# A change to a kernel

A Trainium2 kernel in raw Bass. Each change is traced through the code before it is run; then its result is given, and at the end why.

## The inputs

The reference program's inputs, by name, type and shape:

~~~text
L0_attn_x: float32 [1, 2048, 128]
L0_attn_Wq: float32 [128, 128]
L0_attn_bq: float32 [128]
L0_attn_Wk: float32 [128, 128]
L0_attn_bk: float32 [128]
L0_attn_Wv: float32 [128, 128]
L0_attn_bv: float32 [128]
L0_attn_Wo: float32 [128, 128]
L0_attn_bo: float32 [128]
L0_ffn_router_w: float32 [16, 128]
L0_ffn_gate_up_proj: float32 [16, 128, 256]
L0_ffn_down_proj: float32 [16, 128, 128]
L0_ffn_shared_gate_w: float32 [512, 128]
L0_ffn_shared_up_w: float32 [512, 128]
L0_ffn_shared_down_w: float32 [128, 512]
L0_c: float32 [1, 128]
L0_wmod: float32 [128, 768]
L1_attn_Wk: float32 [128, 16]
L1_attn_Wv: float32 [128, 16]
L1_attn_Wq: float32 [8, 128, 16]
L1_attn_Wp: float32 [128, 128]
L1_attn_bp: float32 [128]
L1_ffn_W_r: float32 [128, 128]
L1_ffn_W_k: float32 [128, 128]
L1_ffn_W_v: float32 [128, 128]
L1_ffn_mu_r: float32 [128]
L1_ffn_mu_k: float32 [128]
L1_c: float32 [1, 128]
L1_wmod: float32 [128, 768]
~~~

## The kernel

This version passes the check below. Parts that the changes do not touch are left out, as marked.

~~~python
import concourse.bass as bass
from concourse import mybir
from contextlib import ExitStack
F32 = mybir.dt.float32
BF16 = mybir.dt.bfloat16
ALU = mybir.AluOpType
ACT = mybir.ActivationFunctionType
AX = mybir.AxisListType
S = 2048
NC_ = 4
CH = 512
EPS = 1e-5
NEG = -1e30
LEAD = 5
NT = 31
PW = 129
U32 = mybir.dt.uint32
I32 = mybir.dt.int32
def adaln_two_layers(nc, A, out):
    ctx = ExitStack()
    with ctx:
# ... lines 22 to 26 left out
        sems, counts = {}, {}
        def sem(name):
            if name not in sems:
                sems[name] = ctx.enter_context(nc.semaphore(name))
                counts[name] = 0
            return sems[name]
        def add(eng, fn, sig=None, after=(), by=1):
            tok = None
            if sig is not None:
                sem(sig)
                counts[sig] += by
                tok = (sig, counts[sig])
            queues[eng].append((fn, sig, by, [t for t in after if t is not None]))
            return tok
        def dma(dst, src, sig, after=(), eng="sp"):
# ... lines 42 to 52 left out
        Qs = sb("Qs", [128, 16, 2 * CH], BF16)
        Q1 = Qs[:, :, :].rearrange("p h n -> p (h n)").rearrange("p (h n) -> p h n", h=8)
        Ks = sb("Ks", [128, 8, S], BF16)
        Va = sb("Va", [128, 16, 16, 32])
        V1 = sb("V1", [128, 16, 32])
        xs = sb("xs", [128, 16, 128])
        hT = sb("hT", [128, 1 + S])
        xh = sb("xh", [128, 8, 128])
        PT = [sb(f"PT{i}", [128, 1024]) for i in range(4)]
# ... lines 62 to 68 left out
        Os = sb("Os", [128, 2, CH])
        rl = sb("rl", [128, 16, 16])
        vw = sb("vw", [128, 2, 4, 128])
        vwT = sb("vwT", [128, 2, CH])
# ... lines 73 to 87 left out
        XP = sb("XP", [128, 16, PW])
        OH = sb("OH", [128, 16, 16])
        OHb = sb("OHb", [128, 16, 16], BF16)
        Ub = sb("Ub", [128, 128], BF16)
        onesb = sb("onesb", [128, 128], BF16)
        LT = sb("LT", [128, 16, 16])
        iti = sb("iti", [128, 33], I32)
        itf = sb("itf", [128, 33])
# ... lines 96 to 98 left out
        sgT, suT = sb("sgT", [128, CH]), sb("suT", [128, CH])
        sdT = sb("sdT", [128, 4, 128])
# ... lines 101 to 104 left out
        mur, muk, omr, omk = (sb(n, [128, 1]) for n in ("mur", "muk", "omr", "omk"))
        desc = sb("desc", [128, 16])
# ... lines 107 to 115 left out
        lg, eq, wv_ = (rt[:, 4 * i:4 * i + 4, :] for i in range(3))
        lm = sb("lm", [128, 16])
        wm = sb("wm", [128, 4])
        At = [pb("At0", [128, 1024]), pb("At1", [128, 1024])]
        Sb = [pb("Sb0", [128, CH]), pb("Sb1", [128, CH])]
        Ob = pb("Ob", [128, CH])
        Mb = pb("Mb", [128, CH])
# ... lines 123 to 130 left out
        lx = [dma(xs[:, 0:4, :], xd[:, 0:4, :], "ld_x0")]
# ... lines 132 to 142 left out
        dma(wm_sb[0][:, 256:768], A["L0_wmod"][:, 256:768], "ld_wm")
        lw = dma(wm_sb[1][:, 0:768], A["L1_wmod"], "ld_wm")
        def load_rest():
            for dst, src in ((woT[:, :], A["L0_attn_Wo"]),
                             (boB[:, :], A["L0_attn_bo"].partition_broadcast(128)),
                             (bpB[:, :], A["L1_attn_bp"].partition_broadcast(128)),
                             (rwT[:, :], A["L0_ffn_router_w"]),
                             (sgT[:, :], A["L0_ffn_shared_gate_w"]), (suT[:, :], A["L0_ffn_shared_up_w"]),
                             (sdT[:, :, :], A["L0_ffn_shared_down_w"].rearrange("(b f) h -> f b h", f=128)),
                             (wk1[:, :], A["L1_attn_Wk"]), (wv1[:, :], A["L1_attn_Wv"]),
                             (wq1[:, :], A["L1_attn_Wq"].rearrange("c d q -> c (d q)")),
                             (wp1[:, :], A["L1_attn_Wp"]),
                             (wr[:, :], A["L1_ffn_W_r"]), (wkk[:, :], A["L1_ffn_W_k"]), (wvv[:, :], A["L1_ffn_W_v"]),
                             (mur[:, :], col(A["L1_ffn_mu_r"])), (muk[:, :], col(A["L1_ffn_mu_k"]))):
                t = dma(dst, src, "ld_w1")
            return t
        free = {k: None for k in ("M", "O", "S0", "S1", "A0", "A1")}
        t_mh = add("po", lambda e: e.memset(mh[:, :], -0.5), "c1")
        c0 = add("po", lambda e: e.memset(idf[:, :], 0.0), "c0")
        t_id = add("po", lambda e: e.affine_select(out=idf[:, :], in_=idf[:, :], compare_op=ALU.not_equal, fill=1.0,
                                                   base=0, pattern=[[-1, 128]], channel_multiplier=1), "c1", [c0])
        t_one = add("po", lambda e: e.memset(hT[:, 0:1], 0.0), "c1")
        c2 = add("dv", lambda e: e.memset(onesf[:, :], 1.0), "c2")
        t_qz = [add("dv", lambda e: e.memset(Qs[:, :, 0:CH].bitcast(F32), 0.0), "c2")]
        t_va = [add("po", lambda e: e.memset(Va[:, 0:4, :, :], 1.0), "c4")]
        def more_constants():
            add("po", lambda e: e.memset(mq[:, :], 0.0), "c0")
            c0 = add("po", lambda e: e.memset(mk[:, :], 0.0), "c0")
            add("po", lambda e: e.affine_select(out=mq[:, :], in_=mq[:, :], compare_op=ALU.is_ge, fill=NEG,
                                                base=0, pattern=[[-1, 128]], channel_multiplier=1), "c1", [c0])
            add("po", lambda e: e.affine_select(out=mk[:, :], in_=mk[:, :], compare_op=ALU.is_ge, fill=NEG,
                                                base=0, pattern=[[1, 128]], channel_multiplier=-1), "c1")
            add("po", lambda e: e.iota(iti[:, 0:32], [[1, 32]], base=0, channel_multiplier=0), "c5")
            add("po", lambda e: e.iota(iti[:, 32:33], [[1, 1]], base=0, channel_multiplier=1), "c5")
            add("po", lambda e: e.memset(Ub[:, :], 1.0), "c5")
            add("po", lambda e: e.memset(onesb[:, :], 1.0), "c5")
            c5 = add("po", lambda e: e.memset(XP[:, 0, :], 0.0), "c5")
# ... lines 180 to 193 stand in the diff
            return add("dv", lambda e: e.tensor_tensor(cs[:, :], cc[:, :], csg[:, :], ALU.mult), "dv_set", [t, lc])
        def mod_columns(items, ready):
            for i, k in items:
                j = (0, 1, 3, 4)[k]
                tm = add("pe", lambda e, i=i, j=j, k=k: e.matmul(Mb[:, 4 * i + k:4 * i + k + 1],
                         wm_sb[i][:, 128 * j:128 * j + 128], cs[:, i:i + 1], start=True, stop=True),
                         "pe_set", [ready, tcs, free["M"]])
            for i in range(2):
# ... lines 202 to 205 left out
                t = add("dv", lambda e, i=i, o=o, ks=ks: e.tensor_copy(mc[:, i, ks[0]:ks[-1] + 1], Mb[:, o:o + len(ks)]), "dv_set", [tm])
                t = add("dv", lambda e, i=i, ks=ks: e.tensor_scalar(mc[:, i, ks[0] + 1:ks[-1] + 1:2], mc[:, i, ks[0] + 1:ks[-1] + 1:2],
                                                                    1.0, None, ALU.add), "dv_set", [t])
                free["M"] = t
                for k in ks:
                    tmc[i, k] = t
        def gates():
            for i in range(2):
                t = add("dv", lambda e, i=i: e.tensor_scalar(cb[:, i, :], onesf[:, :], cs[:, i:i + 1], None, ALU.mult),
                        "dv_set", [tcs, c2])
            for i in range(2):
                for k, j in enumerate((2, 5)):
                    g = 2 * i + k
                    tm = add("pe", lambda e, i=i, j=j, g=g: e.matmul(Mb[:, 128 * g:128 * g + 128],
                             cb[:, i, :], wm_sb[i][:, 128 * j:128 * j + 128], start=True, stop=True), "pe_set", [t, lw, free["M"]])
            Mv = Mb[:, :].rearrange("p (g n) -> p g n", g=4)
            add("dv", lambda e: e.tensor_scalar(gt[:, 0, :, :], Mv, 0.0, 2.0, ALU.is_ge, ALU.mult), "dv_set", [tm])
            gf = gB[:, :, :].rearrange("p g n -> p (g n)")
            t2 = add("dv", lambda e: e.tensor_copy(gf, Mb[:, :]), "dv_set")
            free["M"] = t2
            t2 = add("dv", lambda e: e.scalar_tensor_tensor(PT[2][:, CH:], gf, -1.0, gf, ALU.mult, ALU.max), "dv_set", [t2])
            t2 = add("dv", lambda e: e.tensor_scalar(PT[2][:, CH:], PT[2][:, CH:], 0.25, None, ALU.max), "dv_set", [t2])
            return add("dv", lambda e: e.scalar_tensor_tensor(gf, PT[2][:, 0:CH], -1.0, PT[2][:, CH:], ALU.add, ALU.mult), "dv_set", [t2])
        def scale_w(w, g):
            return add("po", lambda e: e.tensor_tensor(w[:, :], w[:, :], gB[:, g, :], ALU.mult), "po_set", [tg, l1])
        xh_tok = [None, None]
        ln_tok = {}
        def ln_a(c, x_ready, xt=None):
            own = xt is None
            xh_free = xh_tok[c % 2] if own else t_zx
            if xt is None:
                xt = lambda t: xh[:, t % 8, :]
            for t_ in range(4 * c, 4 * c + 4):
                a = add("dv", lambda e, t_=t_: e.bn_stats(st[:, t_, :], xs[:, t_, :]), "dv_ln", [x_ready])
            for t_ in range(4 * c, 4 * c + 4):
                a = add("dv", lambda e, t_=t_: e.bn_aggr(mv[:, t_, :], st[:, t_, :]), "dv_ln", [a])
            cs_ = slice(4 * c, 4 * c + 4)
            b = add("po", lambda e: e.tensor_scalar(ve[:, cs_], mv[:, cs_, 1], EPS, None, ALU.add), "po_ln", [a])
            b = add("po", lambda e: e.tensor_tensor(rs[:, cs_], ve[:, cs_], mh[:, :], ALU.pow), "po_ln", [b, t_mh])
            ln_tok[c] = (b, xh_free, xt, own)
        def ln_n(c):
            b, xh_free, xt, own = ln_tok[c]
            for t_ in range(4 * c, 4 * c + 4):
                d = add("dv", lambda e, t_=t_: e.tensor_scalar(xt(t_), xs[:, t_, :], mv[:, t_, 0:1], rs[:, t_:t_ + 1],
                                                               ALU.subtract, ALU.mult), "dv_xh", [b, xh_free])
            ln_tok[c] = (d, xt, own)
        def ln_b(c, layer, second, bank, bkey, hT_free):
            d, xt, own = ln_tok[c]
            k = 2 if second else 0
            for j in range(4):
                p = add("pe", lambda e, j=j: e.transpose(bank[:, 128 * j:128 * j + 128], xt(4 * c + j), idf[:, :]),
                        "pe_ln", [d, free[bkey], t_id])
            f = add("ac", lambda e: e.activation(hT[:, 1 + CH * c:1 + CH * c + CH], bank, ACT.Identity,
# ... lines 259 to 264 left out
        def hc(c, a=0, b=CH):
            return hT[:, 1 + CH * c + a:1 + CH * c + b]
        split_state = {"n": 0, "wr": [[], []]}
        def split(bank, bkey, ready, rows, bias, scale, place, sub="po"):
            n = split_state["n"]
            split_state["n"] += 1
            s = n % 2
            prev = split_state["wr"][s]
            f = qf[0:rows, s, :]
            if bias is None:
                a = add("ac", lambda e: e.activation(f, bank[0:rows, :], ACT.Copy, scale=scale), "ac_sp", [ready] + prev)
            else:
                a = add("ac", lambda e: e.activation(f, bank[0:rows, :], ACT.Identity, bias=bias, scale=scale), "ac_sp",
                        [ready, tbq] + prev)
            free[bkey] = a
# ... lines 280 to 286 stand in the diff
        RUNS = {"q": ((0, 3, 0), (3, 2, 1), (5, 1, 2)), "k": ((0, 3, 0), (3, 2, 0), (5, 1, 0))}
        def store_rows(kind, scr, parts, sig, tok):
            rows, _, n = parts.shape
            for j, k, p0 in RUNS[kind]:
                src = parts[:, p0:p0 + k, :] if kind == "k" else parts[:, p0:p0 + 1, :].to_broadcast([rows, k, n])
                t = dma(scr[j:j + k].rearrange("s p n -> p s n"), src, sig, [tok])
            return t
        t_q, t_k, t_v, hts = [], [], [], []
        def slab0(which, c, parts, tok):
            cols = slice(CH * c, CH * c + CH) if which == "k" else slice(CH * (c % 2), CH * (c % 2) + CH)
            scr = scratch[which][:, :, CH * c:CH * c + CH]
            tw = store_rows(which, scr, parts, f"sw{which}{c}", tok)
            for par in range(2):
                slab = Ks[48 * par:48 * par + 48, :, cols] if which == "k" else Qs[48 * par:48 * par + 48, par:16:2, cols]
# ... lines 301 to 304 left out
        def project_k(c, bank, key):
            p = add("pe", lambda e: e.matmul(bank[:, :], wkT[:, :], hc(c), start=True, stop=True), "pe_pr", [hts[c][0], free[key], l0])
            t_k.append(split(bank, key, p, 128, bk[:, :], 1.0, lambda parts, g: slab0("k", c, parts, g), "dv")[1])
        def project_q(c, bank=Mb, key="M", sub="po"):
            p = add("pe", lambda e: e.matmul(bank[:, :], wqT[:, :], hc(c), start=True, stop=True), "pe_pr", [hts[c][0], free[key], l0])
            t_q.append(split(bank, key, p, 128, bqs[:, :], 8.0 ** -0.5, lambda parts, g: slab0("q", c, parts, g), sub)[1])
        def project_v(c):
            for j in range(4):
                p = add("pe", lambda e, j=j: e.matmul(Ob[:, 128 * j:128 * j + 128], hc(c, 128 * j, 128 * j + 128), wvT[:, :],
                                                      start=True, stop=True), "pe_pr", [free["O"], hts[c][0], lv])
            for j in range(4):
                t = add("dv", lambda e, j=j: e.tensor_tensor(
                    Va[:, 4 * c + j, :, 0:8], Ob[:, 128 * j:128 * j + 128].rearrange("p (h d) -> p h d", d=8),
                    bvB[:, :].rearrange("p (h d) -> p h d", d=8), ALU.add), "dv_v", [p, t_va[c], lv])
            free["O"] = t
            t_v.append(t)
        def turn0(c):
            hts.append(ln_b(c, 0, False, At[c % 2][:, 0:CH], f"A{c % 2}", None))
        def output_bias0(c):
            return add("po", lambda e: e.tensor_tensor(xs[:, 4 * c:4 * c + 4, :], xs[:, 4 * c:4 * c + 4, :],
                       boB[:, :].unsqueeze(1).to_broadcast([128, 4, 128]), ALU.add), "po_xb", [hts[c][1], t_dn])
        def attention(L, units, smm, stmm, vmm, width, dcols, d_ready, shift_dst, wout, t_wout, x_ready, s_ready, st_ready,
                      before=(), hooks=(), on_chunk=None):
# ... lines 328 to 337 left out
            def at(step, fn):
                later.setdefault(step, []).append(fn)
# ... lines 340 to 351 left out
                free[f"S{b}"] = add("dv", lambda e: e.tensor_reduce(mx[:, u, 4 * qt + h4, kb:kb + 1], Sb[b][:, 0:n], AX.X, ALU.max),
                               f"at_mx", [p])
# ... lines 354 to 356 left out
                    a = add("dv", lambda e: e.tensor_reduce(nm[:, u, :], mx[:, u, :, 0:nk], AX.X, ALU.max, negate=True),
                            f"at_nm", [free[f"S{b}"]])
# ... lines 359 to 361 left out
                    a = add("po", lambda e: e.tensor_copy(z[:, :, 0], nv), f"at_n3", [a])
                    a = add("po", lambda e: e.tensor_tensor(rv, nv, z[:, :, 0], ALU.subtract), f"at_n3", [a])
                    a = add("po", lambda e: e.tensor_copy(z[:, :, 1], rv), f"at_n3", [a])
                    t_n3 = add("po", lambda e: e.tensor_tensor(z[:, :, 2], rv, z[:, :, 1], ALU.subtract), f"at_n3", [a])
# ... lines 366 to 393 left out
            def emit_pv(j, pair):
# ... lines 395 to 399 left out
                for i in range(2):
                    g = 2 * pair + i
                    p = add("pe", lambda e, g=g, i=i: e.matmul(Ob[32 * g:32 * g + 32, lo:CH], vmm(u, kt, g),
                            PT[slot][:, CH * i + lo:CH * i + CH], start=(kt == 0), stop=True,
                            skip_group_check=(kt > 0), tile_position=(0, 32 * g)), f"at_pv", [ex_tok[(j, pair)], free["O"], d_ready(u, kt)])
# ... lines 405 to 407 left out
            def finish(u, j, p):
# ... lines 409 to 413 left out
                def turn():
# ... lines 415 to 422 left out
                        w = add("dv", lambda e, qt=qt: e.tensor_tensor(
                            vw[:, c % 2, qt, 4 * dcols * quad:4 * dcols * quad + 4 * dcols].rearrange("p (g d) -> p g d", d=dcols),
                            Mq[:, 4 * qt:4 * qt + 4, 0:dcols],
                            rl[:, u, 4 * qt:4 * qt + 4].unsqueeze(2).to_broadcast([128, 4, dcols]), ALU.mult),
                            f"at_vw", [r, vw_tok[c % 2]])
                    free["M"] = w
                    if quad == nq - 1:
# ... lines 430 to 438 left out
                        def project(a):
# ... lines 440 to 444 left out
                            xv = xs[:, 4 * c:4 * c + 4, :]
                            x = add("dv", lambda e: e.tensor_tensor(xv, xv, Mb[:, :].rearrange("p (t n) -> p t n", t=4), ALU.add),
                                    f"at_x", [p, ("po_xb", counts["po_xb"])])
# ... lines 448 to 454 left out
            now = [-2]
# ... lines 456 to 494 left out
            while later:
                now[0] += 1
# ... lines 497 to 504 left out
        def s0(u, _):
# ... lines 506 to 508 left out
            for qt, kb in order:
                for h4 in range(4):
                    hd = 4 * quad + h4
                    q0 = CH * (c % 2) + 128 * qt
                    r.append((qt, h4, kb, [((0, CH), Qs[0:96, hd, q0:q0 + 128], Ks[0:96, hd // 2, CH * kb:CH * kb + CH], True, True)]))
            return r
        def st0(u, kt, pair):
            c, quad = units0[u]
            q0 = CH * (c % 2)
            return 0, [((CH * i, CH * i + CH), Ks[0:99, (4 * quad + 2 * pair + i) // 2, 128 * kt:128 * kt + 128],
                        Qs[0:99, 4 * quad + 2 * pair + i, q0:q0 + CH], True, True) for i in range(2)]
        def sh0(u, h4):
            c, quad = units0[u]
            return Qs[96:99, 4 * quad + h4, CH * (c % 2):CH * (c % 2) + CH]
        R = {}
        def route(c, bank, key):
            ts = slice(4 * c, 4 * c + 4)
            R[c] = ln_b(c, 0, True, bank[:, :], key, hts[c][0])
            for j in range(4):
                p = add("pe", lambda e, j=j: e.matmul(bank[:, 16 * j:16 * j + 16], hc(c, 128 * j, 128 * j + 128), rwT[:, :],
                                                      start=True, stop=True), "ff_lg", [R[c][0], free[key], l1])
            a = add("dv", lambda e: e.tensor_copy(lg, bank[:, 0:64].rearrange("p (t n) -> p t n", t=4)), "ff_r", [p])
            free[key] = a
# ... lines 532 to 538 stand in the diff
        def next_q(c, x, p, at, now):
            if c + 2 < 4:
# ... lines 541 to 604 stand in the diff
        for t in range(15):
# ... lines 606 to 613 stand in the diff
            v = Kf[:, K0:K0 + n]
            K0 += n
            return v
        cmp_ = kv(256).rearrange("p (n k) -> p n k", n=16)
        tot, til, sta, end, s128 = (kv(16) for _ in range(5))
        post = kv(256).rearrange("p (t n) -> p t n", t=16)
# ... lines 620 to 627 stand in the diff
        a = add("dv", lambda e: e.tensor_reduce(sta, cmp_, AX.X, ALU.add), "ff_p", [a])
        add("dv", lambda e: e.tensor_tensor(end, sta, til, ALU.add), "ff_p", [a])
        a = add("dv", lambda e: e.tensor_scalar(s128, sta, 128.0, None, ALU.mult), "ff_p")
        t_end = a
        a = add("dv", lambda e: e.tensor_tensor(post, Mb[:, 0:256].rearrange("p (t n) -> p t n", t=16), sq(s128.unsqueeze(1)),
                                                ALU.add), "ff_p", [a])
        free["M"] = a
        a = add("dv", lambda e: e.tensor_tensor(post, post, OH[:, :, :], ALU.mult), "ff_p", [a])
        a = add("dv", lambda e: e.tensor_reduce(posf, post, AX.X, ALU.add), "ff_p", [a])
        t_pos = add("dv", lambda e: e.tensor_copy(posu[:, :], posf), "ff_p", [a])
        t_sc = add("ac", lambda e: e.activation(XP[:, :, 128], lm[:, :], ACT.Sigmoid), "ff_sc", [R["oh"], t_zx])
        a = add("dv", lambda e: e.tensor_tensor(cm2, end.unsqueeze(1).to_broadcast([128, NT, 16]),
                                                itf[:, 0:NT].unsqueeze(2).to_broadcast([128, NT, 16]), ALU.is_le), "ff_p", [t_end])
        a = add("dv", lambda e: e.tensor_reduce(ef, cm2, AX.X, ALU.add), "ff_p", [a])
        a = add("dv", lambda e: e.tensor_scalar(ef, ef, 15.0, 128.0, ALU.min, ALU.mult), "ff_p", [a])
        a = add("dv", lambda e: e.tensor_scalar(ef, ef, itf[:, 32:33], None, ALU.add), "ff_p", [a])
        t_idx = add("dv", lambda e: e.tensor_copy(idxu[:, :], ef), "ff_p", [a])
        off = lambda v: bass.IndirectOffsetOnAxis(ap=v, axis=0)
        for t in range(16):
# ... lines 647 to 654 stand in the diff
        wall = A["L0_ffn_experts"]
        wtok, wfree = {}, {}
        def fetch_w(i):
            wtok[i] = add("po", lambda e: e.indirect_dma_start(out=Wt[i % NW], out_offset=None, in_=wall,
                          in_offset=off(idxu[:, i:i + 1])), f"wt{i % NW}", [t_idx, pv0, wfree.get(i - NW)], by=16)
        for i in range(NW):
            fetch_w(i)
        xtok = {}
        for b_ in range(0, NT, 4):
            e_ = min(b_ + 4, NT)
# ... lines 665 to 706 stand in the diff
        hs_t, gu_t, a_t, at_t, rf = {}, {}, {}, {}, {}
        def st_t1(i):
            k = i % 2
            p = add("pe", lambda e: e.transpose(banks["t1"][k], XS[:, i, 0:128], idf[:, :]), "m_t1", [xtok[i], bf["t1"][k]])
            bf["t1"][k] = hs_t[i] = add("ac", lambda e: e.activation(hS[i % 4], banks["t1"][k], ACT.Identity,
                bias=mc[:, 0, 2:3], scale=mc[:, 0, 3:4]), "m_h", [p, gu_t.get(i - 4), pv0])
        def st_gu(i):
            k = i % 2
            gu_t[i] = p = add("pe", lambda e: e.matmul(banks["gu"][k], hS[i % 4], Wt[i % NW][:, 0:256], start=True, stop=True),
                              "m_gu", [hs_t[i], wtok[i], bf["gu"][k]])
            G, U, sc = banks["gu"][k][:, 0:128], banks["gu"][k][:, 128:256], XS[:, i, 128:129]
            a = add("ac", lambda e: e.activation(sgS[i % 4], G, ACT.Sigmoid, scale=sc), "m_sg", [p, rf.get((i - 4, "sg"))])
            b = add("dv", lambda e: e.scalar_tensor_tensor(sgS[i % 4], G, sc, sgS[i % 4], ALU.mult, ALU.mult), "m_d", [a])
            d = add("dv", lambda e: e.scalar_tensor_tensor(acS[i % 4], U, sc, sgS[i % 4], ALU.mult, ALU.mult), "m_d",
# ... lines 721 to 723 left out
        def st_t2(i):
# ... lines 725 to 728 left out
        def st_y(i):
            k = i % 2
            p = add("pe", lambda e: e.matmul(banks["y"][k], aT[i % 4], Wt[i % NW][:, 256:384], start=True, stop=True), "m_y",
                    [at_t[i], bf["y"][k]])
            rf[i, "y"] = wfree[i] = p
            y = add("dv", lambda e: e.tensor_tensor(YS[:, i, :], banks["y"][k], gB[:, 1, :], ALU.mult), "m_ys", [p])
            bf["y"][k] = y
            if i % 4 == 3 or i == NT - 1:
                b_ = i // 4 * 4
# ... lines 738 to 758 stand in the diff
            ln_a(c, xd1[c])
            ln_n(c)
        def setup1a(c, bank, key):
# ... lines 762 to 768 stand in the diff
                scr = scratch["k1"][:, :, cols]
                tw = store_rows("k", scr, parts, f"k1w{c}", g)
                return [tw, dma(Ks[0:96, 7, cols], scr.rearrange("j d n -> (j d) n"), f"k1{c}", [tw, pv0])]
            def place_q(parts, g):
                scr = scratch["q1"][:, :, cols]
# ... lines 774 to 787 stand in the diff
        def s1(u, _):
            c, quad = units1[u]
            r = []
            for qt in range(4):
                for kb in range(c + 1):
                    for h4 in range(4):
                        qap = Q1[0:96, 4 * quad + h4, CH * c + 128 * qt:CH * c + 128 * qt + 128]
                        n = CH if kb < c else 128 * (qt + 1)
                        m = [((0, n), qap, Ks[0:96, 7, CH * kb:CH * kb + n], True, True)]
                        if kb == c:
                            m.append(((n - 128, n), idb[:, :], mq[:, :], False, True))
                        r.append((qt, h4, kb, m))
            return r
        def st1(u, kt, pair):
# ... lines 802 to 805 left out
            for i in range(2):
                hd = 4 * quad + 2 * pair + i
                r.append(((CH * i + lo, CH * i + CH), Ks[0:99, 7, 128 * kt:128 * kt + 128],
                          Q1[0:99, hd, CH * c + lo:CH * c + CH], True, True))
                if diag:
                    r.append(((CH * i + lo, CH * i + lo + 128), idb[:, :], mk[:, :], False, True))
# ... lines 812 to 818 left out
        mt = Vf[:, 3072:3072 + 10 * CH].rearrange("p (a n) -> p a n", n=CH)
        def mix_start(c, x, p, at, now):
            s = 5 * (c % 2)
            xr, xk, kr, sr, vv = (mt[:, s + i, :] for i in range(5))
            hp = hT[:, CH * c:CH * c + CH]
            old = mixed.get(c - 2)
            def a0():
                mixed[c, "h"] = ln_b(c, 1, True, Mb[:, :], "M", h1[c][0])
# ... lines 827 to 833 stand in the diff
                mixed[c, "xk"] = d
                mixed[c, "d"] = d2
            def a1b():
                p = add("pe", lambda e: e.matmul(Mb[:, :], wkk[:, :], xk, start=True, stop=True), "cm_p", [mixed[c, "xk"], free["M"]])
                a = add("dv", lambda e: e.tensor_scalar(kr, Mb[:, :], 0.0, None, ALU.max), "cm_d", [p])
                free["M"] = a
                mixed[c, "k"] = add("dv", lambda e: e.tensor_tensor(kr, kr, kr, ALU.mult), "cm_d", [a])
            def a2():
                for j in range(4):
                    p = add("pe", lambda e, j=j: e.matmul(Mb[:, 128 * j:128 * j + 128], xr[:, 128 * j:128 * j + 128], wr[:, :],
                                                          start=True, stop=True), "cm_p", [mixed[c, "d"], free["M"]])
                free["M"] = mixed[c, "s"] = add("ac", lambda e: e.activation(sr, Mb[:, :], ACT.Sigmoid), "cm_a", [p])
            def a3():
                for j in range(4):
                    p = add("pe", lambda e, j=j: e.matmul(Mb[:, 128 * j:128 * j + 128], kr[:, 128 * j:128 * j + 128], wvv[:, :],
                                                          start=True, stop=True), "cm_p", [mixed[c, "k"], free["M"], t_wvv])
                a = add("dv", lambda e: e.tensor_tensor(vv, sr, Mb[:, :], ALU.mult), "cm_d", [p, mixed[c, "s"]])
                free["M"] = a
                mixed[c] = a
                xv = xs[:, 4 * c:4 * c + 4, :]
                a = add("dv", lambda e: e.tensor_tensor(xv, xv, vv.rearrange("p (t n) -> p t n", t=4), ALU.add), "cm_d",
                        [a, mixed[c, "h"][1]])
                mixed["out"] = dma(out.rearrange("a (t p) n -> p (a t) n", p=128)[:, 4 * c:4 * c + 4, :], xv, "st_out", [a])
            for k, fn in ((1, lambda: ln_a(c, x)), (4, lambda: ln_n(c)), (6, a0), (7, a1), (9, a1b), (10, a2), (12, a3)):
                at(now + k, fn)
        attention(1, units1, s1, st1, lambda u, kt, g: V1[:, kt, :], width1, 16, lambda u, kt: t_v1s[kt // 4],
                  lambda u, h4: Q1[96:99, 4 * units1[u][1] + h4, CH * units1[u][0]:CH * units1[u][0] + CH],
# ... lines 861 to 870 stand in the diff
        block = ctx.enter_context(nc.Block())
        @block.sync
        def _(e):
            tail = queues["sp"].pop()
            run("sp", e)
            for s, v in tail[3]:
                e.wait_ge(sems[s], v)
# ... lines 878 to 884 left out
        def _(e):
            run("ac", e)
        @block.gpsimd
        def _(e):
            run("po", e)
_TURNED = ('L0_attn_Wq', 'L0_attn_Wk', 'L0_attn_Wv', 'L0_attn_Wo', 'L0_ffn_router_w', 'L0_ffn_shared_gate_w',
           'L0_ffn_shared_up_w', 'L0_ffn_shared_down_w', 'L1_ffn_W_r', 'L1_ffn_W_k', 'L1_ffn_W_v')
def kernel(**inputs):
# ... lines 893 to 899 left out
    given['L0_ffn_experts'] = _np.concatenate([given.pop('L0_ffn_gate_up_proj').reshape(2048, 256),
                                               given.pop('L0_ffn_down_proj').reshape(2048, 128)], axis=1)
# ... lines 902 to 914 left out
~~~

## The check

Each version is built for the chip and then run in the instruction-level simulator with its race detector on. The run must end, and the outputs must be finite and agree with the reference within bounds. A version can fail by a data race, a semaphore race, a deadlock, NaN or inf, wrong values, a read of memory that it has not written, or a refusal by the build. The simulator fills memory that was never written with NaN and refuses most reads of bytes that still belong to an earlier tile.

## Change 1, to the kernel above

~~~diff
--- before.py
+++ after.py
@@ -180,14 +180,18 @@
             t_ub = add("po", lambda e: e.affine_select(out=Ub[:, :], in_=Ub[:, :], compare_op=ALU.is_gt, fill=0.0,
                                                        base=0, pattern=[[1, 128]], channel_multiplier=-1), "c5", [c5])
             t_zx = dma(sorted_x.rearrange("(i p) n -> p i n", p=128), XP[:, 0:1, :].to_broadcast([128, NT, PW]), "zx", [c5], eng="po")
+            return t_ub, t_zx
+        def late_constants():
             t_v1 = add("dv", lambda e: e.memset(V1[:, :, :], 1.0), "c2")
             for n in range(16):
-                add("dv", lambda e, n=n: e.memset(desc[:, n:n + 1], float(16 - n)), "c2")
+                t_de = add("dv", lambda e, n=n: e.memset(desc[:, n:n + 1], float(16 - n)), "c2")
             t_it = add("dv", lambda e: e.tensor_copy(itf[:, :], iti[:, :]), "dv_it", [t_ub])
             add("dv", lambda e: e.tensor_scalar(k128[:, :], itf[:, 0:16], 128.0, None, ALU.mult), "dv_it", [t_it])
-            add("dv", lambda e: e.tensor_tensor(LT[:, :, :], itf[:, 0:16].unsqueeze(2).to_broadcast([128, 16, 16]),
-                                                itf[:, 0:16].unsqueeze(1).to_broadcast([128, 16, 16]), ALU.is_gt), "dv_it", [t_it])
-            return t_ub, t_zx, t_v1
+            t_it = add("dv", lambda e: e.tensor_tensor(LT[:, :, :], itf[:, 0:16].unsqueeze(2).to_broadcast([128, 16, 16]),
+                                                       itf[:, 0:16].unsqueeze(1).to_broadcast([128, 16, 16]), ALU.is_gt), "dv_it", [t_it])
+            add("dv", lambda e: e.tensor_scalar(omr[:, :], mur[:, :], -1.0, 1.0, ALU.mult, ALU.add), "dv_om", [l1])
+            t_om = add("dv", lambda e: e.tensor_scalar(omk[:, :], muk[:, :], -1.0, 1.0, ALU.mult, ALU.add), "dv_om")
+            R.update(v1=t_v1, desc=t_de, it=t_it, om=t_om)
         tmc = {}
         def mod_silu():
             t = add("ac", lambda e: e.activation(csg[:, :], cc[:, :], ACT.Sigmoid), "ac_set", [lc])
@@ -280,7 +284,7 @@
             p = [q3[0:rows, s, i, :] for i in range(3)]
             b = add("ac", lambda e: e.activation(p[0], f, ACT.Copy), "ac_sp", [a])
             r = add(sub, lambda e: e.tensor_tensor(f, f, p[0], ALU.subtract), sub + "_sp", [b])
-            d = add("dv", lambda e: e.tensor_copy(p[1], f), "dv_sp", [r])
+            d = add(sub, lambda e: e.tensor_copy(p[1], f), sub + "_sp", [r])
             g = add(sub, lambda e: e.tensor_tensor(p[2], f, p[1], ALU.subtract), sub + "_sp", [d])
             split_state["wr"][s] = place(q3[0:rows, s, :, :], g)
             return split_state["wr"][s]
@@ -532,7 +536,7 @@
             b4 = lambda v: v.to_broadcast([128, 4, 16])
             a = add("dv", lambda e: e.tensor_reduce(lm[:, ts], lg, AX.X, ALU.max), "ff_r", [a])
             a = add("dv", lambda e: e.tensor_tensor(eq, lg, b4(lm[:, ts].unsqueeze(2)), ALU.is_equal), "ff_r", [a])
-            a = add("dv", lambda e: e.tensor_tensor(wv_, eq, b4(desc[:, :].unsqueeze(1)), ALU.mult), "ff_r", [a])
+            a = add("dv", lambda e: e.tensor_tensor(wv_, eq, b4(desc[:, :].unsqueeze(1)), ALU.mult), "ff_r", [a, R["desc"]])
             a = add("dv", lambda e: e.tensor_reduce(wm[:, :], wv_, AX.X, ALU.max), "ff_r", [a])
             a = add("dv", lambda e: e.tensor_tensor(OH[:, ts, :], wv_, b4(wm[:, :].unsqueeze(2)), ALU.is_equal), "ff_r", [a])
             R["oh"] = add("dv", lambda e: e.tensor_copy(OHb[:, ts, :], OH[:, ts, :]), "ff_r", [a])
@@ -541,64 +545,101 @@
                 q_free[c + 2] = [p]
                 at(now + 1, lambda: project_q(c + 2))
             if c < 3:
-                at(now + 1, lambda: ln_a(c, x, lambda t: XP[:, t, 0:128]))
-                at(now + 4, lambda: ln_n(c))
-                at(now + 6, lambda: route(c, Mb, "M"))
+                at(now + 3, lambda: ln_a(c, x, lambda t: XP[:, t, 0:128]))
+                at(now + 6, lambda: ln_n(c))
+                at(now + 8, lambda: route(c, Mb, "M"))
+        ams = [PT[2][:, 0:CH], PT[2][:, CH:], PT[3][:, 0:CH], PT[3][:, CH:]]
+        bsg, bt = (PT[i][:, :].rearrange("p (k n) -> p k n", k=2) for i in range(2))
+        am_free, bt_tok, bsg_tok = [None] * 4, [None, None], [None, None]
+        hfree, xd1, pend = {}, {}, []
+        def shared_up(c, bl):
+            k, s = bl % 2, bl % 4
+            pvs = ("at_pv", counts["at_pv"])
+            G, U = At[k][:, 0:CH], At[k][:, CH:]
+            for W, O_ in ((sgT, G), (suT, U)):
+                p = add("pe", lambda e, W=W, O_=O_: e.matmul(O_, W[:, 128 * bl:128 * bl + 128], hc(c), start=True, stop=True),
+                        "ff_sh", [R[c][0], free[f"A{k}"], l1])
+            a = add("ac", lambda e: e.activation(bsg[:, k, :], G, ACT.Sigmoid), "ff_sg", [p, bsg_tok[k], pvs])
+            b = add("dv", lambda e: e.tensor_tensor(bt[:, k, :], G, bsg[:, k, :], ALU.mult), "ff_d", [a, bt_tok[k], pvs])
+            bsg_tok[k] = b
+            d = add("dv", lambda e: e.tensor_tensor(ams[s], U, bt[:, k, :], ALU.mult), "ff_d", [b, am_free[s]])
+            bt_tok[k] = free[f"A{k}"] = d
+            hfree[c] = p
+            return s, d
+        def shared_down(c, bl, s, tok):
+            bank, key = ((Ob, "O"), (Sb[1], "S1"))[c % 2]
+            for j in range(4):
+                p = add("pe", lambda e, j=j: e.matmul(bank[:, 128 * j:128 * j + 128], ams[s][:, 128 * j:128 * j + 128], sdT[:, bl, :],
+                        start=(bl == 0 and j == 0), stop=True, skip_group_check=not (bl == 0 and j == 0)), "ff_y",
+                        [tok, free[key], t_dn])
+            am_free[s] = p
+            if bl == 3:
+                xv = xs[:, 4 * c:4 * c + 4, :]
+                x = add("dv", lambda e: e.tensor_tensor(xv, xv, bank[:, :].rearrange("p (t n) -> p t n", t=4), ALU.add), "ff_x", [p])
+                free[key] = x
+                xd1[c] = x
+        def shared_block(c, bl):
+            pend.append((c, bl) + shared_up(c, bl))
+            if len(pend) > 2:
+                shared_down(*pend.pop(0))
+        def shared_flush():
+            while pend:
+                shared_down(*pend.pop(0))
         tcs = mod_silu()
         ln_a(0, lx[0])
         mod_columns([(0, 0), (0, 1)], lwa)
         tbq = add("dv", lambda e: e.tensor_scalar(bqs[:, :], bq[:, :], 8.0 ** -0.5, None, ALU.mult), "dv_set", [l0])
+        ln_a(1, lx[1])
         ln_n(0)
-        ln_a(1, lx[1])
         turn0(0)
+        ln_n(1)
+        turn0(1)
+        ln_a(2, lx[2])
         project_k(0, Sb[1], "S1")
-        ln_n(1)
+        ln_n(2)
+        turn0(2)
+        ln_a(3, lx[3])
         project_q(0, Sb[0], "S0", "dv")
-        ln_a(2, lx[2])
-        turn0(1)
+        ln_n(3)
+        turn0(3)
+        for c in range(1, 4):
+            t_va.append(add("po", lambda e, c=c: e.memset(Va[:, 4 * c:4 * c + 4, :, :], 1.0), "c4"))
         project_k(1, Sb[1], "S1")
         project_v(0)
-        t_va += [add("po", lambda e, c=c: e.memset(Va[:, 4 * c:4 * c + 4, :, :], 1.0), "c4") for c in (1,)]
-        ln_n(2)
-        ln_a(3, lx[3])
-        turn0(2)
         project_k(2, Sb[0], "S0")
-        t_va += [add("po", lambda e, c=c: e.memset(Va[:, 4 * c:4 * c + 4, :, :], 1.0), "c4") for c in (2, 3)]
-        ln_n(3)
-        turn0(3)
+        project_v(1)
         project_k(3, Sb[1], "S1")
         t_idb = add("po", lambda e: e.tensor_copy(idb[:, :], idf[:, :]), "c1", [t_id])
         t_k1 = add("po", lambda e: e.memset(Ks[96:128, :, :].bitcast(U32), 0x3F803F80), "c4", [t_idb])
         t_qz.append(add("po", lambda e: e.memset(Qs[:, :, CH:2 * CH].bitcast(F32), 0.0), "c4", [t_k1]))
-        for c in range(1, 4):
+        for c in range(2, 4):
             project_v(c)
         l1 = load_rest()
         mod_columns([(0, 2), (0, 3), (1, 0), (1, 1), (1, 2), (1, 3)], lw)
         tg = gates()
-        t_ub, t_zx, t_v1 = more_constants()
+        t_ub, t_zx = more_constants()
         t_wo = scale_w(woT, 0)
         scale_w(boB, 0)
         scale_w(bpB, 2)
         t_wp = scale_w(wp1, 2)
         t_wvv = scale_w(wvv, 3)
         t_dn = add("po", lambda e: e.tensor_tensor(sdT[:, :, :], sdT[:, :, :], gB[:, 1, :].unsqueeze(1).to_broadcast([128, 4, 128]), ALU.mult), "po_set")
-        add("dv", lambda e: e.tensor_scalar(omr[:, :], mur[:, :], -1.0, 1.0, ALU.mult, ALU.add), "dv_om", [l1])
-        t_om = add("dv", lambda e: e.tensor_scalar(omk[:, :], muk[:, :], -1.0, 1.0, ALU.mult, ALU.add), "dv_om")
         for c in range(4):
             output_bias0(c)
         xd0 = attention(0, units0, s0, st0, lambda u, kt, g: Va[:, kt, 4 * units0[u][1] + g, :],
                         lambda u, kt: 16 if kt is None else 0, 8, lambda u, kt: t_v[kt // 4], sh0, woT, t_wo, None,
                         lambda u, kb: [t_k[kb], t_q[units0[u][0]]],
                         lambda u: [t_k1, t_q[units0[u][0]]],
-                        hooks=[(3, lambda: project_q(1))], on_chunk=next_q)
+                        hooks=[(3, lambda: project_q(1)), (12, late_constants)] +
+                              [(257 + bl, lambda bl=bl: shared_block(0, bl)) for bl in range(4)], on_chunk=next_q)
         pv0 = attention.last_pv
         Vf = Va[:, :, :, :].rearrange("p k h w -> p (k h w)")
         Kf = Ks[:, 0:6, :].rearrange("p k n -> p (k n)").bitcast(F32)
-        bt = Os
-        bsg = vwT
-        xd1 = {}
         ln_a(3, xd0[3], lambda t: XP[:, t, 0:128])
+        shared_block(1, 0)
         ln_n(3)
+        for bl in range(1, 4):
+            shared_block(1, bl)
         route(3, Sb[0], "S0")
         p = add("pe", lambda e: e.matmul(Mb[:, 0:256], Ub[:, :], OHb[:, :, :].rearrange("p t n -> p (t n)"),
                                          start=True, stop=True), "ff_rk", [R["oh"], free["M"], t_ub])
@@ -606,8 +647,8 @@
             p = add("pe", lambda e, t=t: e.matmul(Mb[:, 16 * t + 16:256].rearrange("p (t n) -> p t n", n=16), onesb[:, :],
                     OHb[:, t:t + 1, :].to_broadcast([128, 15 - t, 16]), start=False, stop=True, skip_group_check=True), "ff_rk")
         for t in range(16):
-            p = add("pe", lambda e, t=t: e.matmul(Sb[1][:, 0:16], onesb[:, :], OHb[:, t, :], start=(t == 0), stop=(t == 15)),
-                    "ff_rk", [free["S1"]])
+            p = add("pe", lambda e, t=t: e.matmul(Sb[0][:, 0:16], onesb[:, :], OHb[:, t, :], start=(t == 0), stop=(t == 15)),
+                    "ff_rk", [free["S0"]])
         K0 = 3968
         def kv(n, *shape):
             nonlocal K0
@@ -620,8 +661,8 @@
         cm2 = kv(16 * NT).rearrange("p (i n) -> p i n", i=NT)
         posf, ef = kv(16), kv(NT)
         sq = lambda v: v.to_broadcast([128, 16, 16])
-        a = add("dv", lambda e: e.tensor_copy(tot, Sb[1][:, 0:16]), "ff_p", [p])
-        free["S1"] = a
+        a = add("dv", lambda e: e.tensor_copy(tot, Sb[0][:, 0:16]), "ff_p", [p, R["it"]])
+        free["S0"] = a
         a = add("dv", lambda e: e.tensor_tensor(cmp_, sq(tot.unsqueeze(2)), sq(k128[:, :].unsqueeze(1)), ALU.is_gt), "ff_p", [a])
         a = add("dv", lambda e: e.tensor_reduce(til, cmp_, AX.X, ALU.add), "ff_p", [a])
         a = add("dv", lambda e: e.tensor_tensor(cmp_, LT[:, :, :], sq(til.unsqueeze(1)), ALU.mult), "ff_p", [a])
@@ -647,8 +688,9 @@
             t_sx = add("po", lambda e, t=t: e.indirect_dma_start(out=sorted_x, out_offset=off(posu[:, t:t + 1]),
                        in_=XP[:, t, :], in_offset=None), "sx", [t_pos, t_sc, R[3][1], t_zx], by=16)
         XS = Vf[:, 0:NT * PW].rearrange("p (i n) -> p i n", i=NT)
-        NW = 5
-        Wt = [Vf[:, 4000 + 384 * i:4384 + 384 * i] for i in range(NW)]
+        NW = 16
+        Qf = Qs[:, :, :].rearrange("p h n -> p (h n)").bitcast(F32)
+        Wt = [Qf[:, 384 * i:384 * i + 384] for i in range(NW)]
         ring = lambda k: [Vf[:, 5920 + 512 * k + 128 * i:5920 + 512 * k + 128 * i + 128] for i in range(4)]
         hS, sgS, acS, aT = (ring(k) for k in range(4))
         YS = Kf[:, 0:NT * 128].rearrange("p (i n) -> p i n", i=NT)
@@ -665,42 +707,9 @@
             t = dma(XS[:, b_:e_, :], sorted_x.rearrange("(i p) n -> p i n", p=128)[:, b_:e_, :], f"xs{b_}", [t_sx, pv0])
             for i in range(b_, e_):
                 xtok[i] = t
-        ams = [PT[2][:, 0:CH], PT[2][:, CH:], PT[3][:, 0:CH], PT[3][:, CH:]]
-        am_free, bt_tok, bsg_tok = [None] * 4, [None, None], [None, None]
-        hfree = {}
-        def shared_up(c, bl):
-            k, s = bl % 2, bl % 4
-            G, U = At[k][:, 0:CH], At[k][:, CH:]
-            for W, O_ in ((sgT, G), (suT, U)):
-                p = add("pe", lambda e, W=W, O_=O_: e.matmul(O_, W[:, 128 * bl:128 * bl + 128], hc(c), start=True, stop=True),
-                        "ff_sh", [R[c][0], free[f"A{k}"], l1])
-            a = add("ac", lambda e: e.activation(bsg[:, k, :], G, ACT.Sigmoid), "ff_sg", [p, bsg_tok[k]])
-            b = add("dv", lambda e: e.tensor_tensor(bt[:, k, :], G, bsg[:, k, :], ALU.mult), "ff_d", [a, bt_tok[k]])
-            bsg_tok[k] = b
-            d = add("dv", lambda e: e.tensor_tensor(ams[s], U, bt[:, k, :], ALU.mult), "ff_d", [b, am_free[s]])
-            bt_tok[k] = free[f"A{k}"] = d
-            hfree[c] = p
-            return s, d
-        def shared_down(c, bl, s, tok):
-            bank, key = ((Ob, "O"), (Sb[0], "S0"))[c % 2]
-            for j in range(4):
-                p = add("pe", lambda e, j=j: e.matmul(bank[:, 128 * j:128 * j + 128], ams[s][:, 128 * j:128 * j + 128], sdT[:, bl, :],
-                        start=(bl == 0 and j == 0), stop=True, skip_group_check=not (bl == 0 and j == 0)), "ff_y",
-                        [tok, free[key], t_dn])
-            am_free[s] = p
-            if bl == 3:
-                xv = xs[:, 4 * c:4 * c + 4, :]
-                x = add("dv", lambda e: e.tensor_tensor(xv, xv, bank[:, :].rearrange("p (t n) -> p t n", t=4), ALU.add), "ff_x", [p])
-                free[key] = x
-                xd1[c] = x
-        pend = []
-        for c in range(4):
-            for bl in range(4):
-                pend.append((c, bl) + shared_up(c, bl))
-                if len(pend) > 2:
-                    shared_down(*pend.pop(0))
-        for x in pend:
-            shared_down(*x)
+        for bl in range(4):
+            shared_block(2, bl)
+        shared_flush()
         banks = {"t1": [At[0][:, 0:128], At[0][:, CH:CH + 128]], "gu": [At[1][:, 0:256], At[1][:, CH:CH + 256]],
                  "t2": [Sb[0][:, 0:128], Sb[1][:, 0:128]], "y": [Ob[:, 0:128], Mb[:, 0:128]]}
         bf = {"t1": [free["A0"]] * 2, "gu": [free["A1"]] * 2, "t2": [free["S0"], free["S1"]], "y": [free["O"], free["M"]]}
@@ -738,21 +747,24 @@
                 R["yd"] = dma(sorted_y.rearrange("(i p) n -> p i n", p=128)[:, b_:i + 1, :], YS[:, b_:i + 1, :], "yd", [y])
             if i + NW < NT:
                 fetch_w(i + NW)
-        for i in range(NT + 4):
+        for i in range(NT + 6):
             if i < NT:
                 st_t1(i)
-            for lag, fn in ((1, st_gu), (2, st_t2), (3, st_y)):
+            for lag, fn in ((2, st_gu), (4, st_t2), (6, st_y)):
                 if 0 <= i - lag < NT:
                     fn(i - lag)
         free["A0"], free["A1"] = bf["t1"][(NT - 1) % 2], bf["gu"][(NT - 1) % 2]
         free["S0"], free["S1"] = bf["t2"]
         free["O"], free["M"] = bf["y"]
+        for bl in range(4):
+            shared_block(3, bl)
+        shared_flush()
         for c in range(4):
             for t in range(4 * c, 4 * c + 4):
                 g = add("po", lambda e, t=t: e.indirect_dma_start(out=XP[:, t, 0:128], out_offset=None, in_=sorted_y,
                         in_offset=off(posu[:, t:t + 1])), f"yg{c}", [R["yd"], t_sx], by=16)
             xv = xs[:, 4 * c:4 * c + 4, :]
-            xd1[c] = add("dv", lambda e, xv=xv, c=c: e.tensor_tensor(xv, xv, XP[:, 4 * c:4 * c + 4, 0:128], ALU.add), "ff_x", [g])
+            xd1[c] = add("dv", lambda e, xv=xv, c=c: e.tensor_tensor(xv, xv, XP[:, 4 * c:4 * c + 4, 0:128], ALU.add), "ff_x", [g, xd1[c]])
         F = {"down": hfree}
         t_q1, t_kk, t_v1s, h1 = [], [], [], []
         def setup1n(c):
@@ -762,7 +774,7 @@
             h1.append(ln_b(c, 1, False, bank, key, F["down"][c]))
             add("po", lambda e: e.tensor_tensor(xs[:, 4 * c:4 * c + 4, :], xs[:, 4 * c:4 * c + 4, :],
                 bpB[:, :].unsqueeze(1).to_broadcast([128, 4, 128]), ALU.add), "po_xb", [h1[c][1]])
-        def setup1b(c, bank, key):
+        def setup1b(c, bank, key, sub="po"):
             h = h1[c][0]
             cols = slice(CH * c, CH * c + CH)
             def place_k(parts, g):
@@ -774,14 +786,14 @@
                 tw = store_rows("q", scr, parts, f"q1w{c}", g)
                 return [tw, dma(Q1[0:96, :, cols], scr.rearrange("j (d h) n -> (j d) h n", h=8), f"q1{c}", [tw, pv0])]
             p = add("pe", lambda e: e.matmul(bank[0:16, :], wk1[:, :], hc(c), start=True, stop=True), "pe_p1", [h, free[key]])
-            t_kk.append(split(bank, key, p, 16, None, 1.0, place_k)[1])
+            t_kk.append(split(bank, key, p, 16, None, 1.0, place_k, sub)[1])
             p = add("pe", lambda e: e.matmul(bank[:, :], wq1[:, :], hc(c), start=True, stop=True), "pe_p1", [free[key]])
-            t_q1.append(split(bank, key, p, 128, None, 128.0 ** -0.5, place_q)[1])
+            t_q1.append(split(bank, key, p, 128, None, 128.0 ** -0.5, place_q, sub)[1])
             for j in range(4):
                 p = add("pe", lambda e, j=j: e.matmul(bank[:, 128 * j:128 * j + 16], hc(c, 128 * j, 128 * j + 128), wv1[:, :],
                                                       start=True, stop=True), "pe_p1", [free[key]])
             t = add("dv", lambda e: e.tensor_copy(V1[:, 4 * c:4 * c + 4, 0:16], bank[:, :].rearrange("p (t n) -> p t n", t=4)[:, :, 0:16]),
-                    "dv_v", [p, t_v1])
+                    "dv_v", [p, R["v1"]])
             free[key] = t
             t_v1s.append(t)
         units1 = [(c, q) for c in range(4) for q in range(2)]
@@ -827,7 +839,7 @@
             def a1():
                 h = mixed[c, "h"][0]
                 hb = mixed[max(c - 1, 0), "h"][0]
-                add("dv", lambda e: e.tensor_scalar(xr, hc(c), mur[:, 0:1], None, ALU.mult), "cm_d", [h, hb, old, t_om, t_one])
+                add("dv", lambda e: e.tensor_scalar(xr, hc(c), mur[:, 0:1], None, ALU.mult), "cm_d", [h, hb, old, R["om"], t_one])
                 d = add("dv", lambda e: e.tensor_scalar(xk, hc(c), muk[:, 0:1], None, ALU.mult), "cm_d")
                 d = add("dv", lambda e: e.scalar_tensor_tensor(xk, hp, omk[:, 0:1], xk, ALU.mult, ALU.add), "cm_d", [d])
                 d2 = add("dv", lambda e: e.scalar_tensor_tensor(xr, hp, omr[:, 0:1], xr, ALU.mult, ALU.add), "cm_d")
@@ -861,10 +873,11 @@
                   wp1, t_wp, None,
                   lambda u, kb: [t_kk[kb], t_q1[units1[u][0]]],
                   lambda u: [t_k1, t_q1[units1[u][0]]] + t_kk[0:units1[u][0] + 1],
-                  before=[lambda: setup1n(0), lambda: setup1n(1), lambda: setup1a(0, Mb[:, :], "M"), lambda: setup1b(0, Mb, "M"),
-                          lambda: setup1a(1, Ob[:, :], "O"), lambda: setup1b(1, Ob, "O"), 16, lambda: setup1n(2),
-                          lambda: setup1a(2, Mb[:, :], "M"), lambda: setup1b(2, Mb, "M")],
-                  hooks=[(1, lambda: ln_a(3, xd1[3])), (3, lambda: ln_n(3)), (4, lambda: setup1a(3, Mb[:, :], "M")), (5, lambda: setup1b(3, Mb, "M"))],
+                  before=[lambda: setup1n(0), lambda: setup1a(0, Mb[:, :], "M"), lambda: setup1n(1), lambda: setup1b(0, Mb, "M", "dv"),
+                          lambda: setup1a(1, Ob[:, :], "O"), lambda: setup1b(1, Ob, "O", "dv"), lambda: setup1n(2),
+                          lambda: setup1a(2, Mb[:, :], "M")],
+                  hooks=[(1, lambda: setup1b(2, Mb, "M")), (3, lambda: ln_a(3, xd1[3])), (5, lambda: ln_n(3)),
+                         (6, lambda: setup1a(3, Mb[:, :], "M")), (7, lambda: setup1b(3, Mb, "M"))],
                   on_chunk=mix_start)
         t_out = mixed["out"]
         queues["sp"].append((None, None, 0, [t_out]))
~~~

### Trace

1. Hunks in diff order.
- `more_constants`: V1, desc, itf, k128 and LT move to `late_constants`, with omr/omk; tokens go into `R`.
- `split`: the p[1] copy moves from "dv" to `sub`.
- `route`: adds a wait on `R["desc"]`.
- `next_q`: LN and route move two steps later.
- The shared FFN helpers move ahead of the attention; bsg/bt move from vwT/Os to PT[0]/PT[1]; odd chunks use Sb[1].
- Setup reorder: LN, turns, Va memsets, projections.
- Hooks: `late_constants` at 12, shared blocks of chunk 0 at 257 to 260; chunk 1 around route(3).
- Rank count: Sb[1] becomes Sb[0].
- Wt: five slots in Vf become sixteen in Qs.
- Expert lags 1, 2, 3 become 2, 4, 6; chunk 3 is shared afterwards.
- Final add waits on `xd1[c]`; setup1b takes `sub`; L1 before/hooks reorder.

2. Late constants. Do their names exist at the call? `R = {}` runs before the attention, and `l1`, `t_ub` and `t_zx` are assigned before the hook fires. t_ub follows both iotas on "c5", so `itf` from `iti` is ordered. omr/omk wait l1, the last "ld_w1" count. Readers: `R["desc"]` in route, `R["it"]` on the `tot` copy ahead of k128 and LT, `R["v1"]` in setup1b, `R["om"]` in a1. Units are (chunk, quad), so route(0) comes long after step 12. Each signal keeps one engine: c2, dv_it and dv_om are all "dv". Can the l1 wait block "dv" for ever? The loads sit behind K/Q slab DMAs whose producers precede this hook. Closed.

3. `split` copy. With sub="po", r, d, g all run on GpSimd, each waiting the previous token on "po_sp". All operands are SBUF (qf, q3), so PSUM stays out of reach of that engine. With sub="dv" all are "dv_sp". Legal and ordered.

4. Setup order. xh slots are `t % 8`, so chunks 0 and 2 share. `ln_a(2)` reads `xh_tok[0]` after `turn0(0)`, and `ln_a(3)` reads `xh_tok[1]` after `turn0(1)`. The line storing that token is left out; the call order suits it. turn0 runs 0, 1, 2, 3, so `hts` indices hold. K projections run 0, 1, 2, 3, so `t_k` holds. project_q(0) and project_k(2) share Sb[0] through `free["S0"]`. `t_va` has four entries before project_v(0). project_v runs 0, 1, 2, 3.

5. Shared blocks at 257. Is 257 beyond the attention's last PV? Each of the four chunks has four quads, each with 16 kt: 4 × 4 × 16 = 256 values of j, both pairs in one j. With `now = [-2]` and a `while later` tail, j = 255 plausibly ends before 257, but the loop lines are left out. `pvs = ("at_pv", counts["at_pv"])` covers every PV recorded so far. bsg waits pvs, bt waits pvs, and ams is written by d after b on the same queue with token b. So PT reuse is covered if the last PV was recorded.

6. Ob. Blocks 0 and 1 only fill `pend`; block 2 at 259 issues `shared_down(0, 0)` into Ob on `free["O"]`. That is two further steps for the finish to evacuate. Then (0,0), (0,1) in the hooks; (0,2), (0,3), (1,0), (1,1) during the chunk 1 blocks. Nothing printed uses Ob between, so the first start=True at bl 0, j 0 clears the bank once and later matmuls add or first-write, as the Trainium skill's PSUM page states for flags without first_mm. The finish may still use Os and vwT, which explains moving bsg/bt away.

7. Sb[1]. (1,2) and (1,3) stay pending across route(3) and the rank. Both now use Sb[0] and Mb: the rank count waits `free["S0"]`, set by route's `lg` copy. Sb[1]'s partial sum survives until `shared_block(2, 0)` pops (1,2). Then chunk 2 uses Ob after `free["O"]` was set by (0,3). `shared_flush` ends chunk 2 before `bf` reads the free tokens. Closed.

8. Wt in Qs. 16 × 384 = 6144 fp32; Qs gives 16 × 1024 / 2 = 8192. Fits. The fetch waits `pv0`; all L0 reads of Qs are matmuls issued before the last PV, and the Trainium skill's TensorE page says matmuls complete in program order. Refill: `fetch_w(i + 16)` waits `wfree[i]`, set in st_y(i); semaphores wt0 to wt15 each get a second +16 only after the first was consumed.

9. Does L1 write Q1 over live weights? `q1{c}` waits only [tw, pv0]. But tw descends from xd1[c], which waits the yg gathers, which wait the final `R["yd"]`, which follows every m_ys and so every m_y; m_gu is earlier on the same engine. Ordered. Leftover weight bytes: L1 reads rows 0:96, all rewritten by q1, and 96:99, the shift destination passed to the attention. Rows 99 up are not read.

10. Expert rings of four with lags 2, 4, 6. hS(i) at trip i needs gu(i−4), traced at trip i−2. For i = 4, gu(0) came at trip 2. aT(i), traced at i+4, needs y(i−4), traced at i+2. acS(i), traced at i+2, needs t2(i−4), traced at trip i. All tokens exist if the left-out waits name these stages. Last: i = 36 gives st_y(30). Two-slot banks are held by `bf`, updated within each stage.

11. Chunk 3 after the experts: `free["A0"]` is the m_h of tile 30, `free["A1"]` the last gu reader, `free["S1"]` the t2 release. hc(3) is intact because setup1a(3) waits `hfree[3]`. All four `xd1[c]` exist before the gather loop. PT[0..3] is reused by L1 exponentials: their score matmuls wait `free["A0"]`/`free["A1"]`, which are d tokens after every bsg/bt read, and the PE reads of ams precede them in order.

12. L1 hooks. setup1n(2) follows setup1a(0), so xh slot 0's release is seen. setup1b(2) runs at step 1, and chunk 2's units begin at j = 8 + 16 = 24. setup1b(3) at 7, chunk 3 at j = 48. LN of chunk 3 (3, 5, 6) precedes the mix of chunk 0. How `before` treats its dropped 16 is left out.

13. Forecast: no fault follows from the printed lines. The riskiest new access is the Q1 load over the expert weights, closed by the chain from `R["yd"]` through `[g, xd1[c]]`. The residual doubt is whether 257 follows the final PV and the Ob evacuation. A pass is expected.

Verdict before the run: it passes the check (chance of passing: 80 in 100).

### Result

The version passed the check.

## Why change 1 passed

A near version failed with a data race:

~~~text
RaceCondition: Single-core race (core 0)
READ(xs) without proper synchronization with prior op WRITE(xs) which is DVE instruction #1494, but this READ is only synchronized with DVE instructions through #1493.
Prior Instruction I-10637 : DVE TensorTensor wait:S[ff_y]>=64 out=[dt.float32@xs_set+1536:[[2048, 128], [1, 512]]] in=[dt.float32@xs_set+1536:[[2048, 128], [1, 512]], dt.float32@Sb1_set:[[512, 128], [1, 512]]] op=AluOpType.add  update:S[ff_x]++1
[cut]
~~~

From that version to this one:

~~~diff
--- before.py
+++ after.py
@@ -765,5 +765,5 @@
                         in_offset=off(posu[:, t:t + 1])), f"yg{c}", [R["yd"], t_sx], by=16)
             xv = xs[:, 4 * c:4 * c + 4, :]
-            xd1[c] = add("dv", lambda e, xv=xv, c=c: e.tensor_tensor(xv, xv, XP[:, 4 * c:4 * c + 4, 0:128], ALU.add), "ff_x", [g])
+            xd1[c] = add("dv", lambda e, xv=xv, c=c: e.tensor_tensor(xv, xv, XP[:, 4 * c:4 * c + 4, 0:128], ALU.add), "ff_x", [g, xd1[c]])
         F = {"down": hfree}
         t_q1, t_kk, t_v1s, h1 = [], [], [], []
~~~

Chunk 3's shared FFN now runs after the expert loop. Its `shared_down(3, 3)` ends in a "dv" add that writes `xs[:, 12:16, :]` from `Sb[1]` and stores that token in `xd1[3]`. The final loop then reads the same `xs` on the same engine.

The gathers behind `g` wait `R["yd"]` and `t_sx`. `R["yd"]` follows the `m_ys` multiplies, which precede chunk 3's shared blocks in the DVE queue. So `g` covers the shared adds of chunks 0 to 2 but not chunk 3's. `[g, xd1[c]]` supplies the missing wait.

The near version waits `[g]` alone. Its message names the prior write: a DVE TensorTensor at `xs_set+1536` (3 × 512) reading `Sb1_set`, waiting `S[ff_y]>=64` (4 chunks × 4 blocks × 4 matmuls). The cut message does not name the reader; it is likely the `c == 3` add.

The old kernel also waited `[g]`. There all four shared chunks were queued before the expert loop, so `R["yd"]`, through `m_ys`, covered every one.

The deciding rule comes from the message: DVE queue order alone did not count as synchronization. The Trainium skill's VectorE page likewise says the DRAIN does not make a same-engine read after write safe. It also reports that one intervening DVE op removed the stale read; three adds stand between here. The near version on a chip: not run.

The trace in hindsight. Step 13 cites `[g, xd1[c]]`, but only for the Q1 load over the weights. Step 11 says the `xd1[c]` exist before the gather loop. No step tests why `g` stopped covering chunk 3's `xs` write, so the real risk was closed only in passing.

Step 3, "each waiting the previous token on "po_sp"", is false: r waits b, signalled on "ac_sp". Step 8, "wt0 to wt15 each get a second +16", is false: refills are tiles 16 to 30, fifteen of them, so wt15 gets one increment. Step 11, "which are d tokens after every bsg/bt read", is false for `free["A0"]`: that is the d of block (3, 2), which precedes block (3, 3)'s reads of `bsg[:, 1, :]` and `bt[:, 1, :]`.

Steps 4, 5, 10 and 12 leaned on left-out lines. The pass settles for the simulator the doubts about step 257 and the `Ob` evacuation.

To carry over. When a producer moves past the stage whose completion used to cover it, recheck each later read of its output, even on the same VectorE queue, for a wait or an explicit drain that covers the producer.
